# Filling all four replicated-field groups by broadcast DMA from two packed source tiles, without the PE and ScalarE path for the last group

A Trainium2 kernel in raw Bass, reviewed for correctness before it was run.

## The reference

~~~python
import numpy as np
import jax
import jax.numpy as jnp
def _softmax(x, axis=-1):
    return jax.nn.softmax(x, axis=axis)
def _gelu(x):
    return jax.nn.gelu(x, approximate=True)
def _silu(x):
    return jax.nn.silu(x)
def _sigmoid(x):
    return jax.nn.sigmoid(x)
def _layernorm(x, axis=-1, eps=1e-05):
    m = jnp.mean(x, axis=axis, keepdims=True)
    v = jnp.var(x, axis=axis, keepdims=True)
    return (x - m) / jnp.sqrt(v + eps)
def _scatter_add(tgt, idx, src, axis=0):
    return tgt.at[idx].add(src)
def _segment_sum(src, seg, n):
    return jax.ops.segment_sum(src, seg, n)
kernel_name = 'mk_dlrm_tower_d1_rec_r8_ccbee2'
def setup_inputs(seed: int=0):
    np.random.seed(seed)
    _w = jnp.asarray
    def _rec_inputs():
        import jax
        import jax.numpy as jnp
        _tk = jax.random.key(seed)
        dense_ctx = jax.random.normal(jax.random.fold_in(_tk, 190), (2048, 16), jnp.float32)
        ids = jnp.stack([jax.random.randint(jax.random.fold_in(_tk, 200 + f), (2048,), 0, v, jnp.int32) for f, v in enumerate([1000, 1000, 1000, 1000, 12500, 125000, 1000, 12500, 1250, 125000, 1000, 125000, 1250, 1250, 1000, 1000, 12500, 12500, 1000, 125000, 12500, 12500, 1000, 125000, 1000, 1250, 1000, 1000, 1000, 12500, 1250, 1250])], axis=1)
        tbl_0 = 0.05 * jax.random.normal(jax.random.fold_in(_tk, 500 + 0), (1000, 16), jnp.float32)
        tbl_1 = 0.05 * jax.random.normal(jax.random.fold_in(_tk, 500 + 1), (1000, 16), jnp.float32)
        tbl_2 = 0.05 * jax.random.normal(jax.random.fold_in(_tk, 500 + 2), (1000, 16), jnp.float32)
        tbl_3 = 0.05 * jax.random.normal(jax.random.fold_in(_tk, 500 + 3), (1000, 16), jnp.float32)
        tbl_4 = 0.05 * jax.random.normal(jax.random.fold_in(_tk, 500 + 4), (12500, 16), jnp.float32)
        tbl_5 = 0.05 * jax.random.normal(jax.random.fold_in(_tk, 500 + 5), (125000, 16), jnp.float32)
        tbl_6 = 0.05 * jax.random.normal(jax.random.fold_in(_tk, 500 + 6), (1000, 16), jnp.float32)
        tbl_7 = 0.05 * jax.random.normal(jax.random.fold_in(_tk, 500 + 7), (12500, 16), jnp.float32)
        tbl_8 = 0.05 * jax.random.normal(jax.random.fold_in(_tk, 500 + 8), (1250, 16), jnp.float32)
        tbl_9 = 0.05 * jax.random.normal(jax.random.fold_in(_tk, 500 + 9), (125000, 16), jnp.float32)
        tbl_10 = 0.05 * jax.random.normal(jax.random.fold_in(_tk, 500 + 10), (1000, 16), jnp.float32)
        tbl_11 = 0.05 * jax.random.normal(jax.random.fold_in(_tk, 500 + 11), (125000, 16), jnp.float32)
        tbl_12 = 0.05 * jax.random.normal(jax.random.fold_in(_tk, 500 + 12), (1250, 16), jnp.float32)
        tbl_13 = 0.05 * jax.random.normal(jax.random.fold_in(_tk, 500 + 13), (1250, 16), jnp.float32)
        tbl_14 = 0.05 * jax.random.normal(jax.random.fold_in(_tk, 500 + 14), (1000, 16), jnp.float32)
        tbl_15 = 0.05 * jax.random.normal(jax.random.fold_in(_tk, 500 + 15), (1000, 16), jnp.float32)
        tbl_16 = 0.05 * jax.random.normal(jax.random.fold_in(_tk, 500 + 16), (12500, 16), jnp.float32)
        tbl_17 = 0.05 * jax.random.normal(jax.random.fold_in(_tk, 500 + 17), (12500, 16), jnp.float32)
        tbl_18 = 0.05 * jax.random.normal(jax.random.fold_in(_tk, 500 + 18), (1000, 16), jnp.float32)
        tbl_19 = 0.05 * jax.random.normal(jax.random.fold_in(_tk, 500 + 19), (125000, 16), jnp.float32)
        tbl_20 = 0.05 * jax.random.normal(jax.random.fold_in(_tk, 500 + 20), (12500, 16), jnp.float32)
        tbl_21 = 0.05 * jax.random.normal(jax.random.fold_in(_tk, 500 + 21), (12500, 16), jnp.float32)
        tbl_22 = 0.05 * jax.random.normal(jax.random.fold_in(_tk, 500 + 22), (1000, 16), jnp.float32)
        tbl_23 = 0.05 * jax.random.normal(jax.random.fold_in(_tk, 500 + 23), (125000, 16), jnp.float32)
        tbl_24 = 0.05 * jax.random.normal(jax.random.fold_in(_tk, 500 + 24), (1000, 16), jnp.float32)
        tbl_25 = 0.05 * jax.random.normal(jax.random.fold_in(_tk, 500 + 25), (1250, 16), jnp.float32)
        tbl_26 = 0.05 * jax.random.normal(jax.random.fold_in(_tk, 500 + 26), (1000, 16), jnp.float32)
        tbl_27 = 0.05 * jax.random.normal(jax.random.fold_in(_tk, 500 + 27), (1000, 16), jnp.float32)
        tbl_28 = 0.05 * jax.random.normal(jax.random.fold_in(_tk, 500 + 28), (1000, 16), jnp.float32)
        tbl_29 = 0.05 * jax.random.normal(jax.random.fold_in(_tk, 500 + 29), (12500, 16), jnp.float32)
        tbl_30 = 0.05 * jax.random.normal(jax.random.fold_in(_tk, 500 + 30), (1250, 16), jnp.float32)
        tbl_31 = 0.05 * jax.random.normal(jax.random.fold_in(_tk, 500 + 31), (1250, 16), jnp.float32)
        _rk = jax.random.fold_in(_tk, 7)
        W_top1 = 0.0606339 * jax.random.normal(jax.random.fold_in(_tk, 801), (272, 512), jnp.float32)
        W_top2 = 0.0441942 * jax.random.normal(jax.random.fold_in(_tk, 802), (512, 256), jnp.float32)
        W_top3 = 0.0625 * jax.random.normal(jax.random.fold_in(_tk, 803), (256, 1), jnp.float32)
        b_top1 = jnp.zeros((512,), jnp.float32)
        b_top2 = jnp.zeros((256,), jnp.float32)
        return (dense_ctx, ids, tbl_0, tbl_1, tbl_2, tbl_3, tbl_4, tbl_5, tbl_6, tbl_7, tbl_8, tbl_9, tbl_10, tbl_11, tbl_12, tbl_13, tbl_14, tbl_15, tbl_16, tbl_17, tbl_18, tbl_19, tbl_20, tbl_21, tbl_22, tbl_23, tbl_24, tbl_25, tbl_26, tbl_27, tbl_28, tbl_29, tbl_30, tbl_31, W_top1, b_top1, W_top2, b_top2, W_top3)
    dense_ctx, ids, tbl_0, tbl_1, tbl_2, tbl_3, tbl_4, tbl_5, tbl_6, tbl_7, tbl_8, tbl_9, tbl_10, tbl_11, tbl_12, tbl_13, tbl_14, tbl_15, tbl_16, tbl_17, tbl_18, tbl_19, tbl_20, tbl_21, tbl_22, tbl_23, tbl_24, tbl_25, tbl_26, tbl_27, tbl_28, tbl_29, tbl_30, tbl_31, W_top1, b_top1, W_top2, b_top2, W_top3 = _rec_inputs()
    def _L0_rec_setup():
        import jax, jax.numpy as jnp
        import numpy as np
        NUM_FIELDS = 32
        EMBED_DIM = 16
        BATCH = 512
        CROSS_SIZES = [128, 128, 128]
        def _cin_forward(x, Ws, bs):
            x0 = x
            h = x
            xs = []
            n_layers = len(Ws)
            for i in range(n_layers):
                B, F, E = x0.shape
                G = h.shape[1]
                z = (x0[:, :, None, :] * h[:, None, :, :]).reshape(B, F * G, E)
                y = jax.nn.relu(jnp.einsum('oc,bce->boe', Ws[i], z) + bs[i][None, :, None])
                if i != n_layers - 1:
                    half = y.shape[1] // 2
                    x_keep, h = (y[:, :half, :], y[:, half:, :])
                else:
                    x_keep, h = (y, y)
                xs.append(x_keep)
            return jnp.sum(jnp.concatenate(xs, axis=1), axis=2)
        key = jax.random.key(seed)
        ks = jax.random.split(key, 8)
        x = jax.random.normal(ks[0], (BATCH, NUM_FIELDS, EMBED_DIM), dtype=jnp.float32)
        prev = NUM_FIELDS
        inp = {'x': x}
        for i, cs in enumerate(CROSS_SIZES):
            in_ch = NUM_FIELDS * prev
            scale = 1.0 / np.sqrt(in_ch)
            inp[f'W{i}'] = jax.random.uniform(ks[1 + 2 * i], (cs, in_ch), dtype=jnp.float32, minval=-scale, maxval=scale)
            inp[f'b{i}'] = jax.random.uniform(ks[2 + 2 * i], (cs,), dtype=jnp.float32, minval=-scale, maxval=scale)
            prev = cs // 2
        return inp
    _L0_rec_all = _L0_rec_setup()
    _L0_rec_in = {k: v for k, v in _L0_rec_all.items() if k in ('W0', 'b0', 'W1', 'b1', 'W2', 'b2')}
    del _L0_rec_all
    return {'dense_ctx': dense_ctx, 'ids': ids, 'tbl_0': tbl_0, 'tbl_1': tbl_1, 'tbl_2': tbl_2, 'tbl_3': tbl_3, 'tbl_4': tbl_4, 'tbl_5': tbl_5, 'tbl_6': tbl_6, 'tbl_7': tbl_7, 'tbl_8': tbl_8, 'tbl_9': tbl_9, 'tbl_10': tbl_10, 'tbl_11': tbl_11, 'tbl_12': tbl_12, 'tbl_13': tbl_13, 'tbl_14': tbl_14, 'tbl_15': tbl_15, 'tbl_16': tbl_16, 'tbl_17': tbl_17, 'tbl_18': tbl_18, 'tbl_19': tbl_19, 'tbl_20': tbl_20, 'tbl_21': tbl_21, 'tbl_22': tbl_22, 'tbl_23': tbl_23, 'tbl_24': tbl_24, 'tbl_25': tbl_25, 'tbl_26': tbl_26, 'tbl_27': tbl_27, 'tbl_28': tbl_28, 'tbl_29': tbl_29, 'tbl_30': tbl_30, 'tbl_31': tbl_31, 'W_top1': W_top1, 'b_top1': b_top1, 'W_top2': W_top2, 'b_top2': b_top2, 'W_top3': W_top3, 'L0_rec_W0': _L0_rec_in['W0'], 'L0_rec_b0': _L0_rec_in['b0'], 'L0_rec_W1': _L0_rec_in['W1'], 'L0_rec_b1': _L0_rec_in['b1'], 'L0_rec_W2': _L0_rec_in['W2'], 'L0_rec_b2': _L0_rec_in['b2']}
def reference(dense_ctx, ids, tbl_0, tbl_1, tbl_2, tbl_3, tbl_4, tbl_5, tbl_6, tbl_7, tbl_8, tbl_9, tbl_10, tbl_11, tbl_12, tbl_13, tbl_14, tbl_15, tbl_16, tbl_17, tbl_18, tbl_19, tbl_20, tbl_21, tbl_22, tbl_23, tbl_24, tbl_25, tbl_26, tbl_27, tbl_28, tbl_29, tbl_30, tbl_31, W_top1, b_top1, W_top2, b_top2, W_top3, L0_rec_W0, L0_rec_b0, L0_rec_W1, L0_rec_b1, L0_rec_W2, L0_rec_b2):
    import jax
    import jax.numpy as jnp
    def _L0_rec_ref(x, W0, b0, W1, b1, W2, b2):
        import jax, jax.numpy as jnp
        import numpy as np
        NUM_FIELDS = 32
        EMBED_DIM = 16
        BATCH = 512
        CROSS_SIZES = [128, 128, 128]
        def _cin_forward(x, Ws, bs):
            x0 = x
            h = x
            xs = []
            n_layers = len(Ws)
            for i in range(n_layers):
                B, F, E = x0.shape
                G = h.shape[1]
                z = (x0[:, :, None, :] * h[:, None, :, :]).reshape(B, F * G, E)
                y = jax.nn.relu(jnp.einsum('oc,bce->boe', Ws[i], z) + bs[i][None, :, None])
                if i != n_layers - 1:
                    half = y.shape[1] // 2
                    x_keep, h = (y[:, :half, :], y[:, half:, :])
                else:
                    x_keep, h = (y, y)
                xs.append(x_keep)
            return jnp.sum(jnp.concatenate(xs, axis=1), axis=2)
        return _cin_forward(x, [W0, W1, W2], [b0, b1, b2])
    e = jnp.stack([tbl_0[ids[:, 0]], tbl_1[ids[:, 1]], tbl_2[ids[:, 2]], tbl_3[ids[:, 3]], tbl_4[ids[:, 4]], tbl_5[ids[:, 5]], tbl_6[ids[:, 6]], tbl_7[ids[:, 7]], tbl_8[ids[:, 8]], tbl_9[ids[:, 9]], tbl_10[ids[:, 10]], tbl_11[ids[:, 11]], tbl_12[ids[:, 12]], tbl_13[ids[:, 13]], tbl_14[ids[:, 14]], tbl_15[ids[:, 15]], tbl_16[ids[:, 16]], tbl_17[ids[:, 17]], tbl_18[ids[:, 18]], tbl_19[ids[:, 19]], tbl_20[ids[:, 20]], tbl_21[ids[:, 21]], tbl_22[ids[:, 22]], tbl_23[ids[:, 23]], tbl_24[ids[:, 24]], tbl_25[ids[:, 25]], tbl_26[ids[:, 26]], tbl_27[ids[:, 27]], tbl_28[ids[:, 28]], tbl_29[ids[:, 29]], tbl_30[ids[:, 30]], tbl_31[ids[:, 31]]], axis=1)
    z = _L0_rec_ref(e, L0_rec_W0, L0_rec_b0, L0_rec_W1, L0_rec_b1, L0_rec_W2, L0_rec_b2)
    z = z.reshape(z.shape[0], -1)
    h = jnp.concatenate([z, dense_ctx], axis=1)
    h = jnp.maximum(h @ W_top1 + b_top1, 0.0)
    h = jnp.maximum(h @ W_top2 + b_top2, 0.0)
    y = h @ W_top3
    return y
_drawn_inputs = setup_inputs
def setup_inputs(seed=0):
    import zlib
    import numpy as np
    out = dict(_drawn_inputs(seed))
    spreads = {'b_top1': (0.0, 0.353), 'b_top2': (0.0, 0.402)}
    factors = {'tbl_0': 8.0,
     'tbl_1': 8.0,
     'tbl_2': 8.0,
     'tbl_3': 8.0,
     'tbl_4': 8.0,
     'tbl_5': 8.0,
     'tbl_6': 8.0,
     'tbl_7': 8.0,
     'tbl_8': 8.0,
     'tbl_9': 8.0,
     'tbl_10': 8.0,
     'tbl_11': 8.0,
     'tbl_12': 8.0,
     'tbl_13': 8.0,
     'tbl_14': 8.0,
     'tbl_15': 8.0,
     'tbl_16': 8.0,
     'tbl_17': 8.0,
     'tbl_18': 8.0,
     'tbl_19': 8.0,
     'tbl_20': 8.0,
     'tbl_21': 8.0,
     'tbl_22': 8.0,
     'tbl_23': 8.0,
     'tbl_24': 8.0,
     'tbl_25': 8.0,
     'tbl_26': 8.0,
     'tbl_27': 8.0,
     'tbl_28': 8.0,
     'tbl_29': 8.0,
     'tbl_30': 8.0,
     'tbl_31': 8.0,
     'L0_rec_W0': 8.0,
     'L0_rec_W1': 8.0,
     'L0_rec_W2': 8.0,
     'L0_rec_b0': 4.863,
     'L0_rec_b1': 7.136,
     'L0_rec_b2': 7.496}
    for name, (base, spread) in spreads.items():
        noise = np.random.default_rng([zlib.crc32(name.encode()), seed]).standard_normal(out[name].shape)
        drawn = base * np.exp(spread * noise) if base else spread * noise
        out[name] = jnp.asarray(drawn.astype(out[name].dtype))
    for name, factor in factors.items():
        out[name] = (out[name] * factor).astype(out[name].dtype)
    return out
~~~

## The kernel before

This version passed the check below.

~~~python
from contextlib import ExitStack
import numpy as np
import concourse.bass as bass
import concourse.mybir as mybir
from concourse.alu_op_type import AluOpType as ALU
ACT = mybir.ActivationFunctionType
AX = mybir.AxisListType
F32 = mybir.dt.float32
F32R = mybir.dt.float32r
BF16 = mybir.dt.bfloat16
I32 = mybir.dt.int32
P = 128
BATCH = 2048
FIELDS = 32
EMBED = 16
CROSS = 128
HALF = CROSS // 2
DENSE = 16
TOP1, TOP2 = 512, 256
TILES = BATCH // P
BLOCKS = 4
ROWS = P // BLOCKS
TOK = ROWS * EMBED
KT = FIELDS * HALF // P
GROUPS = 4
DMA_GROUPS = 3
SOURCES = ((0, 1), (2,))
PAIRS = KT // 2
KT0 = 5
STEPS = TILES * BLOCKS + 1
ITEMS = ([(1, 0), (1, 1), (1, 2)] + [x for p in range(5) for x in ((2, p), (1, p + 3))]
         + [(2, 5), (2, 6), (2, 7)])
L1_END, L2_END = ITEMS.index((1, PAIRS - 1)), ITEMS.index((2, PAIRS - 1))
ALL = tuple(range(len(ITEMS)))
CUT = (1, 3, 5, 9, 11, 13, 15)
FULL = tuple(it for it in ALL if it not in CUT)
RING = 4
CUT_RING = 2
PE_TURN = 1
PE_X4, PE_LAYER0 = (1, 3), (9, 11)
PE_SOURCE = 5
PE_REP = 15
LOW_AFTER = 2
DVE_Z0 = (9, 10)
DVE_SUM01, DVE_SUM2, DVE_CUT = 5, 6, 13
TOP1_AT = (8, 10, 12, 14)
ACT_X4, ACT_LAYER0 = (3, 5), (11, 13)
ACT_SOURCE = 7
ACT_REP, ACT_LAYER1, ACT_LAYER2 = 1, 15, 3
SELS = 4 + len(SOURCES)
PARTS = 4
FL = FIELDS // GROUPS
MLP_CHUNKS = BATCH // 512
def build(nc, ids, tables, dense_t, w0a, w0b, w_whole, w_cut, bias, wt1, wt2, wt3, bt1, bt2, sel, out):
    with ExitStack() as ctx:
        def sb(name, shape, dt=F32):
            return ctx.enter_context(nc.sbuf_tensor(name, shape, dt))
        def sem(name):
            return ctx.enter_context(nc.semaphore(name))
        w0_sb = sb("w0_sb", [P, KT0, CROSS])
        w_full = sb("w_full", [P, len(FULL), 2, CROSS])
        w_hi = sb("w_hi", [P, len(CUT), 2, CROSS], F32R)
        w_lo = sb("w_lo", [P, len(CUT), 2, CROSS], F32R)
        bias_sb = sb("bias_sb", [P, 5])
        wt3_sb = sb("wt3_sb", [P, TOP2 // P])
        bt1_sb = sb("bt1_sb", [P, TOP1 // P])
        bt2_sb = sb("bt2_sb", [P, TOP2 // P])
        sel_sb = sb("sel_sb", [P, SELS, P], BF16)
        sel_rep = sel_sb[:, 0, :]
        sel_x4 = sel_sb[:, 1, :]
        sel_next = sel_sb[:, 2, :]
        sel_source = sel_sb[:, 3:3 + len(SOURCES), :]
        ident = sel_sb[:, 3 + len(SOURCES), :]
        ids_sb = sb("ids_sb", [P, FIELDS], I32)
        emb = sb("emb", [P, FIELDS * EMBED])
        rest = sb("rest", [P, EMBED, GROUPS, FL])
        parts = sb("parts", [P, EMBED, GROUPS, PARTS, FL], BF16)
        xs = sb("xs", [P, P, EMBED], BF16)
        x4 = sb("x4", [P, TOK])
        source = sb("source", [P, len(SOURCES), TOK])
        xrep = sb("xrep", [P, 2, GROUPS, GROUPS, TOK])
        z0 = sb("z0", [P, 4, TOK])
        zsq = sb("zsq", [P, TOK])
        z_full = sb("z_full", [P, RING, 2, TOK])
        z_cut = sb("z_cut", [P, CUT_RING, 2, TOK])
        z_hi = sb("z_hi", [P, RING, 2, TOK], F32R)
        z_lo = sb("z_lo", [P, RING, 2, TOK], F32R)
        h0 = sb("h0", [P, 2, TOK])
        h1 = sb("h1", [P, TOK])
        y01 = sb("y01", [P, 2, TOK])
        y2 = sb("y2", [P, TOK])
        cin01 = sb("cin01", [P, BATCH])
        cin2 = sb("cin2", [P, BATCH])
        even = xrep[:, 0, :, :, :].rearrange("p b c t -> p (b c t)")
        odd = xrep[:, 1, :, :, :].rearrange("p b c t -> p (b c t)")
        sel_f32 = odd[:, 0:SELS * P].rearrange("p (m c) -> p m c", m=SELS)
        w0b_sb = odd[:, SELS * P:(SELS + KT0) * P].rearrange("p (k c) -> p k c", k=KT0)
        w_staged = odd[:, 2048:2048 + len(CUT) * 2 * CROSS].rearrange("p (i m c) -> p i m c", m=2, c=CROSS)
        wt1_sb = even[:, 0:3 * TOP1].rearrange("p (k n) -> p k n", k=3)
        wt2_sb = even[:, 2048:2048 + 4 * TOP2].rearrange("p (k n) -> p k n", k=4)
        dense_sb = even[0:DENSE, 4096:4096 + BATCH]
        y_sb = even[0:1, 6144:6144 + BATCH]
        m1_rest = odd.rearrange("p (c m b) -> p c m b", c=4, m=4)
        m1 = [z0[:, :, :]] + [m1_rest[:, c, :, :] for c in range(1, MLP_CHUNKS)]
        m2 = z_full[:, :, :, :].rearrange("p a m t -> p (a m t)").rearrange("p (m b) -> p m b", m=2)
        psum = ctx.enter_context(nc.psum_tensor("psum", [P, 8, 512], F32))
        spread = psum[:, 0:4, :]
        acc0, acc1, acc2 = psum[:, 4, :], psum[:, 5, :], psum[:, 6, :]
        misc = psum[:, 7, :]
        turned = [x.bitcast(BF16).rearrange("p (e b) -> p e b", e=8) for x in (misc, psum[:, 0, :])]
        s_sel, s_w0, s_bias = sem("s_sel"), sem("s_w0"), sem("s_bias")
        s_w, s_top = sem("s_w"), sem("s_top")
        ids_loaded = sem("ids_loaded")
        tiles_begun = sem("tiles_begun")
        gathered = sem("gathered")
        parts_zeroed = sem("parts_zeroed")
        cut = sem("cut")
        turned_done = sem("turned_done")
        xs_ready = sem("xs_ready")
        sel_cast = sem("sel_cast")
        w0_summed = sem("w0_summed")
        w_hi_ready = sem("w_hi_ready")
        w_lo_ready = sem("w_lo_ready")
        x4_spread = sem("x4_spread")
        x4_ready = sem("x4_ready")
        zsq_ready = sem("zsq_ready")
        next_spread = sem("next_spread")
        next_ready = sem("next_ready")
        shifted = sem("shifted")
        z0_ready = sem("z0_ready")
        source_spread = sem("source_spread")
        source_ready = sem("source_ready")
        rep_copied = [sem(f"rep_copied_{g}") for g in range(DMA_GROUPS)]
        rep_spread = sem("rep_spread")
        rep_ready = sem("rep_ready")
        z_ready = sem("z_ready")
        hi_ready = sem("hi_ready")
        lo_ready = sem("lo_ready")
        z_used = sem("z_used")
        l0_done = sem("l0_done")
        h0_ready, h1_ready = sem("h0_ready"), sem("h1_ready")
        y0_ready = sem("y0_ready")
        y1_ready = sem("y1_ready")
        y2_ready = sem("y2_ready")
        y01_summed, y2_summed = sem("y01_summed"), sem("y2_summed")
        m1_acc, m1_ready = sem("m1_acc"), sem("m1_ready")
        m2_acc, m2_ready = sem("m2_acc"), sem("m2_ready")
        m3_acc, m3_ready = sem("m3_acc"), sem("m3_ready")
        stored = sem("stored")
        def wait(eng, semaphore, value):
            if not isinstance(value, int) or value > 0:
                eng.wait_ge(semaphore, value)
        def live(b, it):
            return not (isinstance(b, int) and (b == 0 and ITEMS[it][0] == 2
                                                or b == STEPS - 1 and ITEMS[it][0] == 1))
        def items_until(b, it, kind=ALL):
            if isinstance(b, int) and b < 0:
                return 0
            here = sum(live(b, j) for j in kind if j <= it)
            if isinstance(b, int) and b == 0:
                return here
            return len(kind) * (b - 1) + sum(live(0, j) for j in kind) + here
        def back(b, it, n, kind):
            steps, at = divmod(kind.index(it) - n, len(kind))
            return b + steps, kind[at]
        def slot(i, it, kind, ring):
            return (len(kind) * i + kind.index(it)) % ring
        block = ctx.enter_context(nc.Block())
        @block.sync
        def _(sp):
            ids_v = ids.rearrange("(t p) f -> t p f", p=P)
            sp.dma_start(ids_sb[:, :], ids_v[0]).then_inc(ids_loaded, 16)
            sp.dma_start(sel_f32, sel).then_inc(s_sel, 16)
            sp.dma_start(w0_sb[:, :, :], w0a).then_inc(s_w0, 16)
            sp.dma_start(w0b_sb, w0b).then_inc(s_w0, 16)
            sp.dma_start(bias_sb[:, :], bias).then_inc(s_bias, 16)
            sp.dma_start(w_full[:, :, :, :], w_whole).then_inc(s_w, 16)
            sp.dma_start(w_staged, w_cut).then_inc(s_w, 16)
            sp.dma_start(wt3_sb[:, :], wt3).then_inc(s_top, 16)
            sp.dma_start(bt1_sb[:, :], bt1).then_inc(s_top, 16)
            sp.dma_start(bt2_sb[:, :], bt2).then_inc(s_top, 16)
            def load_ids(t):
                sp.wait_ge(gathered, t * (16 * FIELDS))
                sp.wait_ge(cut, 4 * t - 2)
                sp.dma_start(ids_sb[:, :], ids[bass.ts(t, P), :]).then_inc(ids_loaded, 16)
            def shift_x(n):
                sp.wait_ge(next_ready, n + 1)
                wait(sp, l0_done, n)
                for j in range(1, 4):
                    d = 4 * 4 * j
                    sp.dma_start(z0[0:P - d, j, :], z0[d:P, 0, :]).then_inc(shifted, 16)
                    sp.dma_start(z0[P - d:P, j, :], z0[0:d, 0, :]).then_inc(shifted, 16)
            def copy_rep(n, par):
                sp.wait_ge(source_ready, n + 1)
                for k, groups in enumerate(SOURCES):
                    tiles = GROUPS * len(groups)
                    for at, g in enumerate(groups):
                        wait(sp, z_ready, items_until(n - 1, ITEMS.index((2, 2 * g + 1))))
                        for r in range(GROUPS):
                            sp.dma_start(xrep[:, par, g, r, :],
                                         source[GROUPS * at + r::tiles, k, :].unsqueeze(1)
                                         .broadcast_to([P // tiles, tiles, TOK])
                                         ).then_inc(rep_copied[g], 16)
            def prepare(n, par):
                shift_x(n)
                copy_rep(n, par)
            prepare(0, 0)
            load_ids(1)
            sp.wait_ge(w_lo_ready, 1)
            sp.wait_ge(sel_cast, 1)
            for i in range(1, BLOCKS):
                prepare(i, i % 2)
            with sp.Fori(1, TILES - 1) as t:
                prepare(BLOCKS * t, 0)
                load_ids(t + 1)
                for i in range(1, BLOCKS):
                    prepare(BLOCKS * t + i, i % 2)
            for n in range(BLOCKS * (TILES - 1), BLOCKS * TILES):
                prepare(n, n % 2)
            sp.wait_ge(z_ready, items_until(STEPS - 2, L2_END))
            for k in range(2):
                sp.dma_start(wt1_sb[:, k, :], wt1[k * P:(k + 1) * P, :]).then_inc(s_top, 16)
            sp.dma_start(wt1_sb[0:DENSE, 2, :], wt1[2 * P:2 * P + DENSE, :]).then_inc(s_top, 16)
            sp.dma_start(wt2_sb, wt2.rearrange("(k p) n -> p k n", p=P)).then_inc(s_top, 16)
            sp.dma_start(dense_sb, dense_t).then_inc(s_top, 16)
            for c in range(MLP_CHUNKS):
                sp.wait_ge(m3_ready, c + 1)
                sp.dma_start(out[0:1, bass.ts(c, 512)], y_sb[:, bass.ts(c, 512)]).then_inc(stored, 16)
            sp.wait_ge(stored, 16 * MLP_CHUNKS)
        @block.gpsimd
        def _(pool):
            pool.memset(parts[:, :, :, 3, :], 0.0).then_inc(parts_zeroed, 1)
            def gather_fields():
                for f in range(FIELDS):
                    pool.indirect_dma_start(
                        out=emb[:, f * EMBED:(f + 1) * EMBED], out_offset=None,
                        in_=tables[f], in_offset=bass.IndirectOffsetOnAxis(ids_sb[:, f:f + 1], 0),
                    ).then_inc(gathered, 16)
            pool.wait_ge(ids_loaded, 16)
            gather_fields()
            with pool.Fori(1, TILES) as t:
                pool.wait_ge(ids_loaded, 16 * t + 16)
                pool.sem_inc(tiles_begun, 1)
                gather_fields()
        @block.tensor
        def _(pe):
            def turn(t):
                pe.wait_ge(cut, 4 * t + 4)
                wait(pe, zsq_ready, BLOCKS * t)
                wait(pe, rep_ready, BLOCKS * t)
                for e in range(EMBED):
                    lane = parts[:, e].rearrange("p a b c -> p (a b c)")
                    mm = pe.transpose(turned[e // 8][:, e % 8, :], lane, ident)
                mm.then_inc(turned_done, 1)
            def tokens(i, lo, hi):
                return xs[lo:hi, ROWS * i:ROWS * (i + 1), :].rearrange("p b e -> p (b e)")
            def spread_x4(t, i, n):
                pe.wait_ge(xs_ready, 2 * t + 2)
                wait(pe, y0_ready, n)
                pe.matmul(acc0, sel_next, tokens(i, 0, P), start=True, stop=True).then_inc(next_spread, 1)
                wait(pe, zsq_ready, n)
                pe.matmul(misc, sel_x4, tokens(i, 0, P), start=True, stop=True).then_inc(x4_spread, 1)
            def spread_source(i, n):
                wait(pe, rep_ready, n)
                for k in range(len(SOURCES)):
                    mm = pe.matmul(spread[:, k, :], sel_source[:, k, :], tokens(i, 0, P),
                                   start=True, stop=True)
                mm.then_inc(source_spread, 1)
            def spread_rep(i, n):
                pe.wait_ge(source_ready, n + 1)
                for r in range(GROUPS):
                    lo, hi = 32 * r, 32 * (r + 1)
                    mm = pe.matmul(spread[:, r, :], sel_rep[lo:hi, :], tokens(i, lo, hi),
                                   start=True, stop=True)
                mm.then_inc(rep_spread, 1)
            def layer0(n):
                pe.wait_ge(zsq_ready, n + 1)
                pe.wait_ge(next_ready, n + 1)
                pe.matmul(acc0, w0_sb[:, 4, :], zsq[:, :], start=True, stop=False)
                for j in range(4):
                    if j % 2 == 0:
                        pe.wait_ge(z0_ready, 2 * n + j // 2 + 1)
                    mm = pe.matmul(acc0, w0_sb[:, j, :], z0[:, j, :], start=False, stop=(j == 3))
                mm.then_inc(l0_done, 1)
            def contract(i, b, it):
                layer, p = ITEMS[it]
                acc = acc1 if layer == 1 else acc2
                if p == 0 and layer == 1:
                    wait(pe, y1_ready, b)
                if p == 0 and layer == 2:
                    wait(pe, y2_ready, b - 1)
                first, last = p == 0, p == PAIRS - 1
                if it in FULL:
                    w, z = FULL.index(it), slot(i, it, FULL, RING)
                    pe.wait_ge(z_ready, items_until(b, it))
                    for m in range(2):
                        mm = pe.matmul(acc, w_full[:, w, m, :], z_full[:, z, m, :],
                                       start=(first and m == 0), stop=(last and m == 1))
                else:
                    w, z = CUT.index(it), slot(i, it, CUT, RING)
                    pe.wait_ge(hi_ready, items_until(b, it, CUT))
                    for m in range(2):
                        pe.matmul(acc, w_hi[:, w, m, :], z_hi[:, z, m, :],
                                  start=(first and m == 0), stop=False)
                        pe.matmul(acc, w_lo[:, w, m, :], z_hi[:, z, m, :],
                                  start=False, stop=False)
                    pe.wait_ge(lo_ready, items_until(b, it, CUT))
                    for m in range(2):
                        mm = pe.matmul(acc, w_hi[:, w, m, :], z_lo[:, z, m, :],
                                       start=False, stop=(last and m == 1))
                mm.then_inc(z_used, 1)
            def top1(c, m):
                g, rows, cols = 4 * c + m, bass.ts(c, 512), bass.ts(m, P)
                pe.wait_ge(s_top, 16 * 8)
                pe.wait_ge(y01_summed, 512 // ROWS * (c + 1))
                pe.wait_ge(y2_summed, 512 // ROWS * (c + 1))
                if g < 4:
                    pe.wait_ge(rep_ready, BLOCKS * TILES)
                else:
                    pe.wait_ge(y2_ready, BLOCKS * TILES)
                wait(pe, m1_ready, g - 7)
                pe.matmul(psum[:, g % 8, :], wt1_sb[:, 0, cols], cin01[:, rows], start=True, stop=False)
                pe.matmul(psum[:, g % 8, :], wt1_sb[:, 1, cols], cin2[:, rows], start=False, stop=False)
                pe.matmul(psum[:, g % 8, :], wt1_sb[0:DENSE, 2, cols], dense_sb[:, rows],
                          start=False, stop=True).then_inc(m1_acc, 1)
            def step(t, i, b):
                nt, ni = (t, i + 1) if i + 1 < BLOCKS else (t + 1, 0)
                more = not (isinstance(b, int) and b + 1 >= BLOCKS * TILES)
                for it in range(len(ITEMS)):
                    if more and it == PE_TURN and ni == 0:
                        turn(nt)
                    if more and it == PE_X4[ni == 0]:
                        spread_x4(nt, ni, b + 1)
                    if more and it == PE_SOURCE:
                        spread_source(ni, b + 1)
                    if more and it == PE_LAYER0[ni == 0]:
                        layer0(b + 1)
                    if more and it == PE_REP:
                        spread_rep(ni, b + 1)
                    if not more and b == STEPS - 1 and it in TOP1_AT:
                        top1(0, TOP1_AT.index(it))
                    if live(b, it):
                        contract(i, b, it)
            pe.wait_ge(sel_cast, 1)
            turn(0)
            spread_x4(0, 0, 0)
            spread_source(0, 0)
            pe.wait_ge(w0_summed, 1)
            layer0(0)
            spread_rep(0, 0)
            pe.wait_ge(s_w, 32)
            pe.wait_ge(w_lo_ready, 1)
            for i in range(BLOCKS):
                step(0, i, i)
            with pe.Fori(1, TILES - 1) as t:
                for i in range(BLOCKS):
                    step(t, i, BLOCKS * t + i)
            for b in range(STEPS - 1 - BLOCKS, STEPS):
                step(b // BLOCKS, b % BLOCKS, b)
            for c in range(1, MLP_CHUNKS):
                for m in range(TOP1 // P):
                    top1(c, m)
            for c in range(MLP_CHUNKS):
                rows = bass.ts(c, 512)
                pe.wait_ge(m1_ready, 4 * (c + 1))
                for m in range(TOP2 // P):
                    g = 2 * c + m
                    pe.wait_ge(m1_ready, 8 + g + 1)
                    for k in range(4):
                        mm = pe.matmul(psum[:, g, :], wt2_sb[:, k, bass.ts(m, P)], m1[c][:, k, :],
                                       start=(k == 0), stop=(k == 3))
                    mm.then_inc(m2_acc, 1)
            for c in range(MLP_CHUNKS):
                pe.wait_ge(m2_ready, 2 * (c + 1))
                for k in range(2):
                    mm = pe.matmul(psum[0:1, c, :], wt3_sb[:, k:k + 1], m2[:, k, bass.ts(c, 512)],
                                   start=(k == 0), stop=(k == 1))
                mm.then_inc(m3_acc, 1)
        @block.scalar
        def _(act):
            def take_xs(t):
                act.wait_ge(turned_done, t + 1)
                for half in range(2):
                    act.activation(xs[:, :, 8 * half:8 * half + 8].rearrange("p b e -> p e b"),
                                   turned[half], ACT.Copy).then_inc(xs_ready, 1)
            def take_x4(n):
                act.wait_ge(next_spread, n + 1)
                wait(act, l0_done, n)
                act.activation(z0[:, 0, :], acc0, ACT.Copy).then_inc(next_ready, 1)
                act.wait_ge(x4_spread, n + 1)
                wait(act, z0_ready, 2 * n)
                act.activation(x4[:, :], misc, ACT.Copy).then_inc(x4_ready, 1)
                act.activation(zsq[:, :], misc, ACT.Square).then_inc(zsq_ready, 1)
            def take_source(n):
                act.wait_ge(source_spread, n + 1)
                for copied in rep_copied:
                    wait(act, copied, 4 * 16 * n)
                act.activation(source[:, :, :], spread[:, 0:len(SOURCES), :], ACT.Copy).then_inc(source_ready, 1)
            def take_rep(n, par):
                act.wait_ge(rep_spread, n + 1)
                wait(act, z_ready, items_until(n - 1, L2_END))
                act.activation(xrep[:, par, DMA_GROUPS, :, :], spread, ACT.Copy).then_inc(rep_ready, 1)
            def relu(out_, in_, b):
                return act.activation(out_, in_, ACT.Relu, bias=b)
            def end_layer0(n, par):
                act.wait_ge(l0_done, n + 1)
                wait(act, z_ready, items_until(n - 2, L1_END))
                relu(h0[HALF:P, par, :], acc0[HALF:P, :], bias_sb[HALF:P, 1:2])
                relu(h0[0:HALF, par, :], acc0[HALF:P, :], bias_sb[HALF:P, 1:2]).then_inc(h0_ready, 1)
                wait(act, y01_summed, n - 1)
                relu(y01[0:HALF, par, :], acc0[0:HALF, :], bias_sb[0:HALF, 0:1]).then_inc(y0_ready, 1)
            def end_layer1(n, par):
                act.wait_ge(z_used, items_until(n, L1_END))
                wait(act, z_ready, items_until(n, L2_END))
                relu(h1[0:HALF, :], acc1[0:HALF, :], bias_sb[0:HALF, 3:4])
                relu(h1[HALF:P, :], acc1[0:HALF, :], bias_sb[0:HALF, 3:4]).then_inc(h1_ready, 1)
                relu(y01[HALF:P, par, :], acc1[HALF:P, :], bias_sb[HALF:P, 2:3]).then_inc(y1_ready, 1)
            def end_layer2(n):
                act.wait_ge(z_used, items_until(n + 1, L2_END))
                wait(act, y2_summed, n)
                relu(y2[:, :], acc2, bias_sb[:, 4:5]).then_inc(y2_ready, 1)
            def high_part(i, b, it):
                act.wait_ge(z_ready, items_until(b, it))
                wait(act, z_used, items_until(*back(b, it, RING, CUT)))
                act.activation(z_hi[:, slot(i, it, CUT, RING), :, :],
                               z_cut[:, slot(i, it, CUT, CUT_RING), :, :],
                               ACT.Copy).then_inc(hi_ready, 1)
            def end_top1(c, m):
                act.wait_ge(s_top, 16 * 8)
                act.wait_ge(m1_acc, 4 * c + m + 1)
                relu(m1[c][:, m, :], psum[:, (4 * c + m) % 8, :], bt1_sb[:, m:m + 1]).then_inc(m1_ready, 1)
            def step(t, i, b):
                nt, ni = (t, i + 1) if i + 1 < BLOCKS else (t + 1, 0)
                known, par = isinstance(b, int), i % 2
                has = lambda n: not known or 0 <= n < BLOCKS * TILES
                for it in ALL:
                    if it in CUT and live(b, it):
                        high_part(i, b, it)
                    if it == ACT_REP and has(b) and has(b - 1):
                        take_rep(b, par)
                    if it == 3 and has(b + 1) and ni == 0:
                        take_xs(nt)
                    if it == ACT_X4[ni == 0] and has(b + 1):
                        take_x4(b + 1)
                    if it == ACT_SOURCE and has(b + 1):
                        take_source(b + 1)
                    if known and b == STEPS - 1 and it - 1 in TOP1_AT:
                        end_top1(0, TOP1_AT.index(it - 1))
                    if it == ACT_LAYER2 and has(b - 2):
                        end_layer2(b - 2)
                    if it == ACT_LAYER1 and has(b):
                        end_layer1(b, par)
                    if it == ACT_LAYER0[ni == 0] and has(b + 1):
                        end_layer0(b + 1, 1 - par)
            act.wait_ge(s_sel, 16)
            act.activation(sel_sb[:, :, :], sel_f32, ACT.Copy).then_inc(sel_cast, 1)
            act.wait_ge(s_bias, 16)
            take_xs(0)
            take_x4(0)
            take_source(0)
            end_layer0(0, 0)
            take_rep(0, 0)
            act.wait_ge(w_lo_ready, 1)
            act.wait_ge(sel_cast, 1)
            for i in range(BLOCKS):
                step(0, i, i)
            with act.Fori(1, TILES - 1) as t:
                for i in range(BLOCKS):
                    step(t, i, BLOCKS * t + i)
            for b in range(STEPS - 1 - BLOCKS, STEPS):
                step(b // BLOCKS, b % BLOCKS, b)
            end_layer2(STEPS - 2)
            for c in range(1, MLP_CHUNKS):
                for m in range(TOP1 // P):
                    end_top1(c, m)
            for g in range(2 * MLP_CHUNKS):
                c, m = divmod(g, 2)
                act.wait_ge(m2_acc, g + 1)
                relu(m2[:, m, bass.ts(c, 512)], psum[:, g, :], bt2_sb[:, m:m + 1]).then_inc(m2_ready, 1)
            for c in range(MLP_CHUNKS):
                act.wait_ge(m3_acc, c + 1)
                act.activation(y_sb[:, bass.ts(c, 512)], psum[0:1, c, :], ACT.Copy).then_inc(m3_ready, 1)
        @block.vector
        def _(dve):
            emb_v = emb[:, :].rearrange("p (r c e) -> p e r c", r=GROUPS, c=FL)
            def cut_parts(t):
                dve.wait_ge(gathered, 16 * FIELDS * (t + 1))
                wait(dve, turned_done, t)
                dve.tensor_copy(parts[:, :, :, 0, :], emb_v).then_inc(cut, 1)
                dve.wait_ge(cut, 4 * t + 1)
                dve.tensor_tensor(rest[:, :, :, :], emb_v, parts[:, :, :, 0, :], ALU.subtract).then_inc(cut, 1)
                dve.wait_ge(cut, 4 * t + 2)
                dve.tensor_copy(parts[:, :, :, 1, :], rest[:, :, :, :]).then_inc(cut, 1)
                dve.wait_ge(cut, 4 * t + 3)
                dve.tensor_tensor(parts[:, :, :, 2, :], rest[:, :, :, :], parts[:, :, :, 1, :],
                                  ALU.subtract).then_inc(cut, 1)
            def shift_products(n, j):
                if j == 0:
                    dve.wait_ge(x4_ready, n + 1)
                    dve.wait_ge(shifted, 6 * 16 * (n + 1))
                dve.tensor_tensor(z0[:, 2 * j:2 * j + 2, :], z0[:, 2 * j:2 * j + 2, :],
                                  x4[:, :].unsqueeze(1).broadcast_to([P, 2, TOK]),
                                  ALU.mult).then_inc(z0_ready, 1)
            def products(i, b, it):
                layer, p = ITEMS[it]
                par = i % 2
                h, ready, n = (h0[:, par, :], h0_ready, b) if layer == 1 else (h1[:, :], h1_ready, b - 1)
                if p == 0:
                    dve.wait_ge(ready, n + 1)
                if layer == 1 and p % 2 == 0:
                    if p // 2 < DMA_GROUPS:
                        dve.wait_ge(rep_copied[p // 2], 4 * 16 * (n + 1))
                    else:
                        dve.wait_ge(rep_ready, n + 1)
                if it in FULL:
                    z = z_full[:, slot(i, it, FULL, RING), :, :]
                    wait(dve, z_used, items_until(*back(b, it, RING, FULL)))
                else:
                    z = z_cut[:, slot(i, it, CUT, CUT_RING), :, :]
                    before = back(b, it, CUT_RING, CUT)
                    wait(dve, lo_ready, items_until(*before, CUT))
                m = 2 * (p % 2)
                dve.tensor_tensor(z, xrep[:, par if layer == 1 else 1 - par, p // 2, m:m + 2, :],
                                  h.unsqueeze(1).broadcast_to([P, 2, TOK]),
                                  ALU.mult).then_inc(z_ready, 1)
            def low_part(i, b, it):
                dve.wait_ge(hi_ready, items_until(b, it, CUT))
                z = slot(i, it, CUT, RING)
                dve.tensor_tensor(z_lo[:, z, :, :], z_cut[:, slot(i, it, CUT, CUT_RING), :, :],
                                  z_hi[:, z, :, :].bitcast(F32),
                                  ALU.subtract).then_inc(lo_ready, 1)
            def lane_sum(dst, n, src, done):
                dve.tensor_reduce(dst[:, bass.ts(n, ROWS)], src.rearrange("p (b e) -> p b e", e=EMBED),
                                  AX.X, ALU.add).then_inc(done, 1)
            def step(t, i, b):
                known = isinstance(b, int)
                more = not (known and b + 1 >= BLOCKS * TILES)
                for it in range(len(ITEMS)):
                    if live(b, it):
                        products(i, b, it)
                    over, made = divmod(it - LOW_AFTER, len(ITEMS))
                    if made in CUT and not (known and b + over < 0) and live(b + over, made):
                        low_part(i + over, b + over, made)
                    z0_at = DVE_Z0[i == BLOCKS - 1]
                    if more and it in (z0_at, z0_at + 1):
                        shift_products(b + 1, it - z0_at)
                    if it == DVE_SUM01 and not (known and b == 0):
                        dve.wait_ge(y0_ready, b)
                        dve.wait_ge(y1_ready, b)
                        lane_sum(cin01, b - 1, y01[:, 1 - i % 2, :], y01_summed)
                    if it == DVE_SUM2 and not (known and b <= 1):
                        dve.wait_ge(y2_ready, b - 1)
                        lane_sum(cin2, b - 2, y2[:, :], y2_summed)
                    if it == DVE_CUT and i == 2 and not (known and b > BLOCKS * (TILES - 1)):
                        cut_parts(t + 1)
            dve.wait_ge(s_w0, 32)
            dve.tensor_tensor(w0_sb[:, :, :], w0_sb[:, :, :], w0b_sb, ALU.add).then_inc(w0_summed, 1)
            dve.wait_ge(s_w, 32)
            dve.tensor_copy(w_hi[:, :, :, :], w_staged).then_inc(w_hi_ready, 1)
            dve.wait_ge(w_hi_ready, 1)
            dve.tensor_tensor(w_lo[:, :, :, :], w_staged, w_hi[:, :, :, :].bitcast(F32),
                              ALU.subtract).then_inc(w_lo_ready, 1)
            dve.wait_ge(parts_zeroed, 1)
            cut_parts(0)
            for j in range(2):
                shift_products(0, j)
            for i in range(BLOCKS):
                step(0, i, i)
            with dve.Fori(1, TILES - 1) as t:
                for i in range(BLOCKS):
                    step(t, i, BLOCKS * t + i)
            for b in range(STEPS - 1 - BLOCKS, STEPS):
                step(b // BLOCKS, b % BLOCKS, b)
            for it in CUT:
                if it + LOW_AFTER >= len(ITEMS):
                    low_part(STEPS - 1, STEPS - 1, it)
            dve.wait_ge(y2_ready, STEPS - 1)
            lane_sum(cin2, STEPS - 2, y2[:, :], y2_summed)
def _selections():
    part = np.arange(P) % 32 // FL
    field = FL * (np.arange(P) // 32) + np.arange(P) % FL
    col = np.arange(P)
    live = (part < 3)[:, None]
    mats = [live & ((np.arange(P) % FL)[:, None] == 2 * DMA_GROUPS + col[None, :] // HALF)]
    mats.append(live & (field[:, None] == col[None, :] // 4))
    mats.append(live & (field[:, None] == (col[None, :] // 4 + col[None, :] % 4 + 1) % FIELDS))
    for groups in SOURCES:
        k, second = col % (GROUPS * len(groups)), col // HALF
        first = FL * (k % GROUPS) + 2 * np.array(groups)[k // GROUPS]
        mats.append(live & (field[:, None] == (first + second)[None, :]))
    mats.append(col[:, None] == col[None, :])
    return np.ascontiguousarray(np.stack(mats, axis=1).astype(np.float32))
def _shifted_weights(w0):
    w = w0.reshape(CROSS, FIELDS, FIELDS)
    f = np.arange(FIELDS)
    a = np.zeros((KT0, P, CROSS), w0.dtype)
    b = np.zeros((KT0, P, CROSS), w0.dtype)
    for s in range(1, 17):
        j, sub = divmod(s - 1, 4)
        a[j, sub::4] = w[:, f, (f + s) % FIELDS].T
        if s < 16:
            b[j, sub::4] = w[:, (f + s) % FIELDS, f].T
    a[4, 0::4] = w[:, f, f].T
    return [np.ascontiguousarray(x.transpose(1, 0, 2)) for x in (a, b)]
def kernel(**inputs):
    import concourse.bacc as bacc
    from concourse.bass_utils import run_bass_kernel_spmd
    x = {k: np.asarray(v) for k, v in inputs.items()}
    turn = np.r_[HALF:CROSS, 0:HALF]
    def by_item(kind):
        w = {1: x["L0_rec_W1"][turn], 2: x["L0_rec_W2"]}
        w = {n: v.T.reshape(KT, P, CROSS) for n, v in w.items()}
        pairs = [[w[layer][4 * (2 * (p % 2) + m) + p // 2] for m in range(2)]
                 for layer, p in (ITEMS[it] for it in kind)]
        return np.ascontiguousarray(np.array(pairs).transpose(2, 0, 1, 3))
    w0a, w0b = _shifted_weights(x["L0_rec_W0"])
    b0, b1, b2 = x["L0_rec_b0"], x["L0_rec_b1"], x["L0_rec_b2"]
    bias = np.stack([np.r_[b0[:HALF], b0[:HALF]], np.r_[b0[HALF:], b0[HALF:]],
                     np.r_[b1[:HALF], b1[:HALF]], np.r_[b1[HALF:], b1[HALF:]], b2], axis=1)
    arrays = {
        "ids": x["ids"],
        "dense_t": np.ascontiguousarray(x["dense_ctx"].T),
        "w0a": w0a, "w0b": w0b,
        "w_whole": by_item(FULL), "w_cut": by_item(CUT),
        "bias": np.ascontiguousarray(bias),
        "wt1": x["W_top1"], "wt2": x["W_top2"],
        "wt3": np.ascontiguousarray(x["W_top3"].reshape(TOP2 // P, P).T),
        "bt1": np.ascontiguousarray(x["b_top1"].reshape(TOP1 // P, P).T),
        "bt2": np.ascontiguousarray(x["b_top2"].reshape(TOP2 // P, P).T),
        "sel": _selections(),
    }
    for f in range(FIELDS):
        arrays[f"tbl_{f}"] = x[f"tbl_{f}"]
    nc = bacc.Bacc("TRN2", target_bir_lowering=False, num_devices=1)
    aps = {k: nc.dram_tensor(k, a.shape, mybir.dt.from_np(a.dtype), kind="ExternalInput").ap()
           for k, a in arrays.items()}
    tables = [aps.pop(f"tbl_{f}") for f in range(FIELDS)]
    out = nc.dram_tensor("out", (1, BATCH), F32, kind="ExternalOutput").ap()
    build(nc, tables=tables, out=out, **aps)
    r = run_bass_kernel_spmd(nc, [arrays], core_ids=[0])
    return np.asarray(r.results[0]["out"]).reshape(BATCH, 1)
~~~

## The change

The CIN layers need every field pair of `x0` replicated over 64 partitions in `xrep`. Until now three groups were broadcast by DMA from `source`, and the fourth was spread by row-tiled matmuls and copied by ScalarE. This version packs eight tiles into each of two source planes and lets SP broadcast all four groups. That frees TensorE, ScalarE and two PSUM banks from `spread_rep` and `take_rep`. The waits that used `rep_ready` move to `source_ready` or `rep_copied[3]`.

~~~diff
--- before.py
+++ after.py
@@ -22,10 +22,10 @@
 ROWS = P // BLOCKS
 TOK = ROWS * EMBED
 KT = FIELDS * HALF // P
 GROUPS = 4
-DMA_GROUPS = 3
-SOURCES = ((0, 1), (2,))
+SOURCES = 2
+SOURCE_TILES = KT // SOURCES
 PAIRS = KT // 2
 KT0 = 5
 STEPS = TILES * BLOCKS + 1
 ITEMS = ([(1, 0), (1, 1), (1, 2)] + [x for p in range(5) for x in ((2, p), (1, p + 3))]
@@ -38,17 +38,16 @@
 CUT_RING = 2
 PE_TURN = 1
 PE_X4, PE_LAYER0 = (1, 3), (9, 11)
 PE_SOURCE = 5
-PE_REP = 15
 LOW_AFTER = 2
 DVE_Z0 = (9, 10)
 DVE_SUM01, DVE_SUM2, DVE_CUT = 5, 6, 13
 TOP1_AT = (8, 10, 12, 14)
 ACT_X4, ACT_LAYER0 = (3, 5), (11, 13)
 ACT_SOURCE = 7
-ACT_REP, ACT_LAYER1, ACT_LAYER2 = 1, 15, 3
-SELS = 4 + len(SOURCES)
+ACT_LAYER1, ACT_LAYER2 = 15, 3
+SELS = 3 + SOURCES
 PARTS = 4
 FL = FIELDS // GROUPS
 MLP_CHUNKS = BATCH // 512
 def build(nc, ids, tables, dense_t, w0a, w0b, w_whole, w_cut, bias, wt1, wt2, wt3, bt1, bt2, sel, out):
@@ -65,20 +64,19 @@
         wt3_sb = sb("wt3_sb", [P, TOP2 // P])
         bt1_sb = sb("bt1_sb", [P, TOP1 // P])
         bt2_sb = sb("bt2_sb", [P, TOP2 // P])
         sel_sb = sb("sel_sb", [P, SELS, P], BF16)
-        sel_rep = sel_sb[:, 0, :]
-        sel_x4 = sel_sb[:, 1, :]
-        sel_next = sel_sb[:, 2, :]
-        sel_source = sel_sb[:, 3:3 + len(SOURCES), :]
-        ident = sel_sb[:, 3 + len(SOURCES), :]
+        sel_x4 = sel_sb[:, 0, :]
+        sel_next = sel_sb[:, 1, :]
+        sel_source = sel_sb[:, 2:2 + SOURCES, :]
+        ident = sel_sb[:, 2 + SOURCES, :]
         ids_sb = sb("ids_sb", [P, FIELDS], I32)
         emb = sb("emb", [P, FIELDS * EMBED])
         rest = sb("rest", [P, EMBED, GROUPS, FL])
         parts = sb("parts", [P, EMBED, GROUPS, PARTS, FL], BF16)
         xs = sb("xs", [P, P, EMBED], BF16)
         x4 = sb("x4", [P, TOK])
-        source = sb("source", [P, len(SOURCES), TOK])
+        source = sb("source", [P, SOURCES, TOK])
         xrep = sb("xrep", [P, 2, GROUPS, GROUPS, TOK])
         z0 = sb("z0", [P, 4, TOK])
         zsq = sb("zsq", [P, TOK])
         z_full = sb("z_full", [P, RING, 2, TOK])
@@ -103,9 +101,9 @@
         m1_rest = odd.rearrange("p (c m b) -> p c m b", c=4, m=4)
         m1 = [z0[:, :, :]] + [m1_rest[:, c, :, :] for c in range(1, MLP_CHUNKS)]
         m2 = z_full[:, :, :, :].rearrange("p a m t -> p (a m t)").rearrange("p (m b) -> p m b", m=2)
         psum = ctx.enter_context(nc.psum_tensor("psum", [P, 8, 512], F32))
-        spread = psum[:, 0:4, :]
+        spread = psum[:, 0:SOURCES, :]
         acc0, acc1, acc2 = psum[:, 4, :], psum[:, 5, :], psum[:, 6, :]
         misc = psum[:, 7, :]
         turned = [x.bitcast(BF16).rearrange("p (e b) -> p e b", e=8) for x in (misc, psum[:, 0, :])]
         s_sel, s_w0, s_bias = sem("s_sel"), sem("s_w0"), sem("s_bias")
@@ -129,11 +127,9 @@
         shifted = sem("shifted")
         z0_ready = sem("z0_ready")
         source_spread = sem("source_spread")
         source_ready = sem("source_ready")
-        rep_copied = [sem(f"rep_copied_{g}") for g in range(DMA_GROUPS)]
-        rep_spread = sem("rep_spread")
-        rep_ready = sem("rep_ready")
+        rep_copied = [sem(f"rep_copied_{g}") for g in range(GROUPS)]
         z_ready = sem("z_ready")
         hi_ready = sem("hi_ready")
         lo_ready = sem("lo_ready")
         z_used = sem("z_used")
@@ -191,17 +187,15 @@
                     sp.dma_start(z0[0:P - d, j, :], z0[d:P, 0, :]).then_inc(shifted, 16)
                     sp.dma_start(z0[P - d:P, j, :], z0[0:d, 0, :]).then_inc(shifted, 16)
             def copy_rep(n, par):
                 sp.wait_ge(source_ready, n + 1)
-                for k, groups in enumerate(SOURCES):
-                    tiles = GROUPS * len(groups)
-                    for at, g in enumerate(groups):
-                        wait(sp, z_ready, items_until(n - 1, ITEMS.index((2, 2 * g + 1))))
-                        for r in range(GROUPS):
-                            sp.dma_start(xrep[:, par, g, r, :],
-                                         source[GROUPS * at + r::tiles, k, :].unsqueeze(1)
-                                         .broadcast_to([P // tiles, tiles, TOK])
-                                         ).then_inc(rep_copied[g], 16)
+                for g in range(GROUPS):
+                    wait(sp, z_ready, items_until(n - 1, ITEMS.index((2, 2 * g + 1))))
+                    for r in (0, 2, 1, 3):
+                        sp.dma_start(xrep[:, par, g, r, :],
+                                     source[2 * r + g % 2::SOURCE_TILES, g // 2, :].unsqueeze(1)
+                                     .broadcast_to([P // SOURCE_TILES, SOURCE_TILES, TOK])
+                                     ).then_inc(rep_copied[g], 16)
             def prepare(n, par):
                 shift_x(n)
                 copy_rep(n, par)
             prepare(0, 0)
@@ -246,9 +240,9 @@
         def _(pe):
             def turn(t):
                 pe.wait_ge(cut, 4 * t + 4)
                 wait(pe, zsq_ready, BLOCKS * t)
-                wait(pe, rep_ready, BLOCKS * t)
+                wait(pe, source_ready, BLOCKS * t)
                 for e in range(EMBED):
                     lane = parts[:, e].rearrange("p a b c -> p (a b c)")
                     mm = pe.transpose(turned[e // 8][:, e % 8, :], lane, ident)
                 mm.then_inc(turned_done, 1)
@@ -260,20 +254,13 @@
                 pe.matmul(acc0, sel_next, tokens(i, 0, P), start=True, stop=True).then_inc(next_spread, 1)
                 wait(pe, zsq_ready, n)
                 pe.matmul(misc, sel_x4, tokens(i, 0, P), start=True, stop=True).then_inc(x4_spread, 1)
             def spread_source(i, n):
-                wait(pe, rep_ready, n)
-                for k in range(len(SOURCES)):
+                wait(pe, source_ready, n)
+                for k in range(SOURCES):
                     mm = pe.matmul(spread[:, k, :], sel_source[:, k, :], tokens(i, 0, P),
                                    start=True, stop=True)
                 mm.then_inc(source_spread, 1)
-            def spread_rep(i, n):
-                pe.wait_ge(source_ready, n + 1)
-                for r in range(GROUPS):
-                    lo, hi = 32 * r, 32 * (r + 1)
-                    mm = pe.matmul(spread[:, r, :], sel_rep[lo:hi, :], tokens(i, lo, hi),
-                                   start=True, stop=True)
-                mm.then_inc(rep_spread, 1)
             def layer0(n):
                 pe.wait_ge(zsq_ready, n + 1)
                 pe.wait_ge(next_ready, n + 1)
                 pe.matmul(acc0, w0_sb[:, 4, :], zsq[:, :], start=True, stop=False)
@@ -314,9 +301,9 @@
                 pe.wait_ge(s_top, 16 * 8)
                 pe.wait_ge(y01_summed, 512 // ROWS * (c + 1))
                 pe.wait_ge(y2_summed, 512 // ROWS * (c + 1))
                 if g < 4:
-                    pe.wait_ge(rep_ready, BLOCKS * TILES)
+                    pe.wait_ge(source_ready, BLOCKS * TILES)
                 else:
                     pe.wait_ge(y2_ready, BLOCKS * TILES)
                 wait(pe, m1_ready, g - 7)
                 pe.matmul(psum[:, g % 8, :], wt1_sb[:, 0, cols], cin01[:, rows], start=True, stop=False)
@@ -334,10 +321,8 @@
                     if more and it == PE_SOURCE:
                         spread_source(ni, b + 1)
                     if more and it == PE_LAYER0[ni == 0]:
                         layer0(b + 1)
-                    if more and it == PE_REP:
-                        spread_rep(ni, b + 1)
                     if not more and b == STEPS - 1 and it in TOP1_AT:
                         top1(0, TOP1_AT.index(it))
                     if live(b, it):
                         contract(i, b, it)
@@ -346,9 +331,8 @@
             spread_x4(0, 0, 0)
             spread_source(0, 0)
             pe.wait_ge(w0_summed, 1)
             layer0(0)
-            spread_rep(0, 0)
             pe.wait_ge(s_w, 32)
             pe.wait_ge(w_lo_ready, 1)
             for i in range(BLOCKS):
                 step(0, i, i)
@@ -394,13 +378,9 @@
             def take_source(n):
                 act.wait_ge(source_spread, n + 1)
                 for copied in rep_copied:
                     wait(act, copied, 4 * 16 * n)
-                act.activation(source[:, :, :], spread[:, 0:len(SOURCES), :], ACT.Copy).then_inc(source_ready, 1)
-            def take_rep(n, par):
-                act.wait_ge(rep_spread, n + 1)
-                wait(act, z_ready, items_until(n - 1, L2_END))
-                act.activation(xrep[:, par, DMA_GROUPS, :, :], spread, ACT.Copy).then_inc(rep_ready, 1)
+                act.activation(source[:, :, :], spread, ACT.Copy).then_inc(source_ready, 1)
             def relu(out_, in_, b):
                 return act.activation(out_, in_, ACT.Relu, bias=b)
             def end_layer0(n, par):
                 act.wait_ge(l0_done, n + 1)
@@ -435,10 +415,8 @@
                 has = lambda n: not known or 0 <= n < BLOCKS * TILES
                 for it in ALL:
                     if it in CUT and live(b, it):
                         high_part(i, b, it)
-                    if it == ACT_REP and has(b) and has(b - 1):
-                        take_rep(b, par)
                     if it == 3 and has(b + 1) and ni == 0:
                         take_xs(nt)
                     if it == ACT_X4[ni == 0] and has(b + 1):
                         take_x4(b + 1)
@@ -458,11 +436,8 @@
             take_xs(0)
             take_x4(0)
             take_source(0)
             end_layer0(0, 0)
-            take_rep(0, 0)
-            act.wait_ge(w_lo_ready, 1)
-            act.wait_ge(sel_cast, 1)
             for i in range(BLOCKS):
                 step(0, i, i)
             with act.Fori(1, TILES - 1) as t:
                 for i in range(BLOCKS):
@@ -507,12 +482,9 @@
                 h, ready, n = (h0[:, par, :], h0_ready, b) if layer == 1 else (h1[:, :], h1_ready, b - 1)
                 if p == 0:
                     dve.wait_ge(ready, n + 1)
                 if layer == 1 and p % 2 == 0:
-                    if p // 2 < DMA_GROUPS:
-                        dve.wait_ge(rep_copied[p // 2], 4 * 16 * (n + 1))
-                    else:
-                        dve.wait_ge(rep_ready, n + 1)
+                    dve.wait_ge(rep_copied[p // 2], 4 * 16 * (n + 1))
                 if it in FULL:
                     z = z_full[:, slot(i, it, FULL, RING), :, :]
                     wait(dve, z_used, items_until(*back(b, it, RING, FULL)))
                 else:
@@ -580,14 +552,13 @@
     part = np.arange(P) % 32 // FL
     field = FL * (np.arange(P) // 32) + np.arange(P) % FL
     col = np.arange(P)
     live = (part < 3)[:, None]
-    mats = [live & ((np.arange(P) % FL)[:, None] == 2 * DMA_GROUPS + col[None, :] // HALF)]
-    mats.append(live & (field[:, None] == col[None, :] // 4))
+    mats = [live & (field[:, None] == col[None, :] // 4)]
     mats.append(live & (field[:, None] == (col[None, :] // 4 + col[None, :] % 4 + 1) % FIELDS))
-    for groups in SOURCES:
-        k, second = col % (GROUPS * len(groups)), col // HALF
-        first = FL * (k % GROUPS) + 2 * np.array(groups)[k // GROUPS]
+    k, second = col % SOURCE_TILES, col // HALF
+    for source in range(SOURCES):
+        first = FL * (k // 2) + 2 * (2 * source + k % 2)
         mats.append(live & (field[:, None] == (first + second)[None, :]))
     mats.append(col[:, None] == col[None, :])
     return np.ascontiguousarray(np.stack(mats, axis=1).astype(np.float32))
 def _shifted_weights(w0):
~~~

## The check

The check is the build for the chip, then a run in the instruction-level simulator with its race detector on. The run must end, and the outputs must be finite and agree with the reference within bounds. The ways it can end:

A. it passes
B. a data race: two accesses to the same memory (SBUF, PSUM or DRAM) that nothing orders, a PSUM bank conflict among them
C. a semaphore race: a wait that different increments can meet, or an increment or clear that is not ordered with a wait and can change what the wait sees
D. deadlock or hang: instructions wait on each other for ever, whether the build finds the cycle, the simulator stops, or the run times out
E. NaN or inf turns up in an output or on the way
F. wrong values: finite, but they differ from the reference by more than the check allows
G. a read of memory that was never written or still holds another tile's data, or an access out of bounds
H. the build refuses the kernel: no space, an operand or instruction that the hardware rules do not allow, or a check of the builder such as low-precision accumulation
I. the chip stops the program with an error

## The review, before the run

**Layout of the new source planes.** An item uses `xrep[..., g, r]` with weight tile `4*r + g`, so partition q must hold field 8r + 2g + q//64.
- `_selections` gives column k = col % 8 the value `first = FL * (k // 2) + 2 * (2 * source + k % 2)`.
- SP reads `source[2 * r + g % 2::SOURCE_TILES, g // 2, :]`. That makes k//2 = r and k%2 = g%2, so first = 8r + 2g.
- Slice row j is column 8j+k, so `second` = j//8. Broadcast to `[16, 8, TOK]` it lands on partitions 8j..8j+7, whose half is also j//8. This matches.
- The `[16, 8, TOK]` broadcast with partition step 8 and starts up to 7 was already used for plane 0.
- `sel` has five matrices in the order x4, next, two sources, ident. That agrees with the slices and with `SELS = 3 + SOURCES`.

**`xrep` reuse.** Copy n overwrites tile n-2, whose last reader is layer 2 at step n-1.
- SP waits `items_until(n - 1, ITEMS.index((2, 2 * g + 1)))`. For g=3 this is item 15.
- In the loop, n=4 gives 16·2 + 8 + 16 = 56, which is 8 products from step 0 and 48 from steps 1 to 3.
- For n=1 it is 8, all of which step 0 produces.

**`rep_copied` counts.** Each group gets four DMAs of 16, so 64 per n. DVE waits `4 * 16 * (n + 1)` before item (1,6).
- `take_source(n+1)` waits for 64(n+1) on all four semaphores before overwriting `source`.
- SP needs that `source_ready` to issue copy n+1, so increments of two trips never mix.

**PSUM banks 0 and 1.** Before `top1`, only `take_source` and `take_xs` read them.
- `spread_source(n)` waits `source_ready >= n`, so the previous plane has been read.
- `turn(t)` writes bank 0 after `source_ready >= 4t`, which covers n = 4t-1.
- The next `spread_source` follows `spread_x4`, which waits `xs_ready` for both halves.
- Banks 2 and 3 stay idle until `top1`, whose first matmul has `start=True`. For g<4, `source_ready >= 64` covers the last reads.

**`xs` reuse.** `take_xs(t)` runs after `turned_done`. `turn(t)` follows `zsq_ready >= 4t` and `source_ready >= 4t`, so every matmul still reading the old `xs` has finished. No `spread_rep` reader remains.

**Deadlock.** SP now holds until item 15 of step n-1 before it can issue `shift_x(n+1)`.
- That shift is needed by DVE only at item 9 or 10 of step n.
- ScalarE reaches `take_source(n+1)` at item 7 of step n. By then `end_layer1(n-1)` has already waited for `z_ready` through L2_END of step n-1, so the extra wait adds no cycle.
- At n=0 copy 3 has no `z_ready` wait.

**Removed prelude waits on ScalarE.** `w_lo_ready` and `sel_cast` protected the staging area in `odd` from `take_rep`. ScalarE no longer writes `xrep` inside the steps. SP keeps both waits before `prepare(1, 1)`. Staging ends at column 3840, below group 3 at 6144.

**Aliases at the tail.**
- `y_sb` lies in even group 3. ScalarE waits `rep_copied` for n=62 in `take_source(63)`, and the step 63 reads are covered by `end_layer1(63)`.
- `m1[3]` lies in odd group 3. `end_layer2(STEPS - 2)` waits `z_used` to the last item, which follows the last DVE reads.
- `wt1_sb`, `wt2_sb` and `dense_sb` load after all step 63 products.

**Numerics.** Group 3 is still the sum of three bf16 parts through a 0/1 selection, and the zeroed fourth part stays finite.

**Leftover names.** `rep_ready`, `rep_spread`, `DMA_GROUPS`, `sel_rep` and `len(SOURCES)` have no remaining uses.

The place that deserves least trust is the group 3 copy in `copy_rep`, with SP's in-order wait ahead of the next shift. The counts close it.

Chances: A 92%, B 2%, C 1%, D 2%, E 0.5%, F 1%, G 0.5%, H 0.5%, I 0.5%.
Forecast: A.

## The result

The version passed the check.

## Why

The pass agrees with what the code orders. No run with a part left out is shown, so each slip below is not run.

**Field placement.** `by_item` picks weight tile `4 * (2 * (p % 2) + m) + p // 2`, which is 4r + g, so partition q of `xrep[:, par, g, r, :]` needs field 8r + 2g + q//64.
- `_selections` sets `first = FL * (k // 2) + 2 * (2 * source + k % 2)`. SP reads `source[2 * r + g % 2::SOURCE_TILES, g // 2, :]`, so k = 2r + g%2 and the field is 8r + 2g plus `second`.
- Slice row j is column 8j + k, so `second` is j//8. The row lands on partitions 8j to 8j+7, where q//64 is also j//8.
- Keeping the old column order `GROUPS * at + r` in SP alone would have paired fields with other weights and given finite wrong values.

**Reuse of `xrep`.** Copy n overwrites tile n-2, last read by layer 2 in step n-1. For group 3 the last readers are items 14 and 15, (2,6) and (2,7). SP waits through `ITEMS.index((2, 2 * g + 1))`, which is 15 for g=3. Stopping at group 2's index, 13, would have let the DMA write under those two reads.

**Reuse of `source`.** `take_source(n)` waits for `4 * 16 * n` on every member of `rep_copied`, now four. Copy n cannot start before `source_ready` reaches n+1, so no increment of trip n fills a wait for trip n-1. Leaving group 3 out would have exposed it. ScalarE reaches this point at item 7 of step n-1, while DVE first waits for group 3 of tile n-1 at item 10 of that step.

**PSUM banks 0 and 1.**
- `wait(pe, source_ready, n)` stands before `spread_source` writes.
- `wait(pe, source_ready, BLOCKS * t)` stands before `turn` uses bank 0.
- `spread_x4` waits `xs_ready` before the next `spread_source`.
- `top1` for g<4, its first use of banks 0 to 3, waits `source_ready` at 64.
- The incrementer of `rep_ready` is gone, and every wait on it went with it.

**SP's queue.** Before `shift_x(n+1)`, SP now waits for item 15 of step n-1 where the old code stopped at item 13. `load_ids(t + 1)` also follows that wait. DVE needs the shift in step n and the new tile's gather in step 4t+2, item 13, so neither is required by the products SP waits for. ScalarE passes item 15 of step n-1 in `end_layer1(n-1)` before it reaches `take_source(n+1)`.

**Tail aliases.** `y_sb` overlies even group 3, now written by DMA. `take_source(63)` has waited for copies 0 to 62, and SP issues the loads of `wt1_sb`, `wt2_sb` and `dense_sb` only after step 63's products. `m1[3]` overlies odd group 3. ScalarE writes it after `end_layer2(STEPS - 2)`, which waits for the last `z_used`.

**What is not settled.** The pass does not say which of these waits are strictly needed. It also shows nothing about the new version's speed.

## On a chip

No chip run is shown, so the time cost of sending group 3 through the DMA queue is open, and so is the strided, broadcast SBUF source (step of 8 partitions, each row repeated 8 times) on real DMA engines. On completion counts, the Trainium skill, "DMA: Bandwidth & Descriptors", says that only the full count shows that a DMA's data landed, and that with several DMAs in flight on one semaphore a partial total can be met early. The code waits for all 64 per group and tile before it reads the copy or overwrites its source.

## The review in hindsight

The forecast of A was right. The deciding steps were the index match between `_selections` and `copy_rep`, and the group 3 count: item 15 for the overwrite, 64 per tile on `rep_copied`, and copy n gated by `source_ready`. The deadlock paragraph also placed the new SP hold against the first needs of DVE and ScalarE instead of only stating that no cycle exists.

One explanation is wrong. The review says the removed ScalarE waits on `w_lo_ready` and `sel_cast` "protected the staging area in `odd` from `take_rep`". The same paragraph notes that staging ends at column 3840 and group 3 begins at 6144, and `take_rep` wrote only group 3. Those waits therefore guarded no overlap with that write. The conclusion stands, because the staging is covered by SP's own waits before `prepare(1, 1)`.

The review also left out `load_ids(t + 1)`, which sits behind the longer SP wait. DVE does not need the tile it leads to until item 13 of step 4t+2, so the omission did not change the answer.

## What to carry to other kernels

When one producer path is removed and another takes over its buffer, list every wait on the removed semaphore and find for each the new event that covers the same read or write, including the uses of that memory under other names at the end of the kernel. Recompute the overwrite wait from the last reader of the added part. Where several DMAs share a completion semaphore, as the Trainium skill, "DMA: Bandwidth & Descriptors", warns, check that the wait takes the full total and that the next batch cannot start before it. After adding a wait to an in-order issuing queue, check the first consumer of everything issued behind it.
